# A change to a kernel

A Trainium2 kernel in raw Bass. Each change is traced through the code before it is run; then its result is given, and at the end why.

## The inputs

From the reference program:

~~~python
kernel_name = 'mk_gnn_ffn_d2_gnn_r8_d787f3'
~~~

The reference program's inputs, by name, type and shape:

~~~text
x: float32 [6250, 256]
src: int32 [106250]
dst: int32 [106250]
edge_weight: float32 [106250]
L0_ffn_Wr: float32 [256, 8]
L0_ffn_br: float32 [8]
L0_ffn_ln_g: float32 [8, 256]
L0_ffn_ln_b: float32 [8, 256]
L0_ffn_W1: float32 [8, 256, 1024]
L0_ffn_b1: float32 [8, 1024]
L0_ffn_W2: float32 [8, 1024, 256]
L0_ffn_b2: float32 [8, 256]
L1_gnn_W1: float32 [256, 256]
L1_gnn_b1: float32 [256]
L1_gnn_W2: float32 [256, 256]
L1_gnn_b2: float32 [256]
L1_gnn_gamma: float32 [256]
L1_gnn_beta: float32 [256]
L1_ffn_attention_mask: float32 [8, 1, 1, 512]
L1_ffn_wr: float32 [256, 1]
L1_ffn_br: float32 [1]
L1_ffn_w1: float32 [256, 1024]
L1_ffn_b1: float32 [1024]
L1_ffn_w2: float32 [1024, 256]
L1_ffn_b2: float32 [256]
~~~

## The kernel

This version passes the check below. Parts that the changes do not touch are left out, as marked.

~~~python
import itertools
from contextlib import ExitStack
import concourse.bass as bass
from concourse import mybir
P = 128
ALU = mybir.AluOpType
ACT = mybir.ActivationFunctionType
F32 = mybir.dt.float32
BF16 = mybir.dt.bfloat16
I32 = mybir.dt.int32
I16 = mybir.dt.int16
AX = mybir.AxisListType
FAR = 1.0e6
EPS = 1.0e-5
HALF_EXPONENTS = 0x5F3759DF
IN_RANGE = "computed on the chip from counts, within its range for any input"
class Chain:
    def __init__(self, engine, sem):
        self.engine, self.sem, self.n, self.loop, self.k = engine, sem, 0, None, 0
    def __call__(self, instruction):
        instruction.then_inc(self.sem, 1)
        if self.loop is None:
            self.n += 1
            self.engine.wait_ge(self.sem, self.n)
        else:
            self.k += 1
            it, first, per = self.loop
            self.engine.wait_ge(self.sem, (it - first) * per + (self.n + self.k))
# ... lines 29 to 35 left out
def gnn_program(nc, x, src, dst, edge_weight, Wr, br, ln_g, ln_b, W1, b1, W2, b2,
                gW1, gb1, gW2, gb2, gamma, beta, fwr, fbr, fw1, fb1, fw2, fb2, out):
    N, D = x.shape
    E = src.shape[0]
    NE, H = W1.shape[0], W1.shape[2]
    T = -(-N // P)
# ... lines 42 to 44 left out
    NBLK = -(-E // P)
    TAIL = E - (NBLK - 1) * P
# ... lines 47 to 49 left out
    NI = -(-(NBLK + T - 1) // U) * U
    ROUNDS = NI // U
    assert U == 16
    NIT = -(-NI // P)
    NIP = NIT * P
    NB8 = NI // 8
    NB4 = -(-NBLK // 4)
# ... lines 57 to 62 left out
    CUTS = [32, 60, 88]
    REG = len(CUTS) + 1
# ... lines 65 to 67 left out
    NBS = [b - a for a, b in zip([0] + FIRST, FIRST + [NBLK])]
    BASES = [sum(n + 1 for n in NBS[:k]) * P for k in range(REG)]
    LENGTHS = [b - a for a, b in zip([0] + ENDS_AT, ENDS_AT)]
    MSGS = BASES[-1] + (NBS[-1] + 1) * P
    MSG_PADS = 16 * (REG + 1)
    NB8B = -(-NBLK // 8)
    assert all(f % 4 == 0 for f in FIRST)
    QUADS = [-(-(n + 2 * T - 1) // 4) for n in NBS]
    NQ = sum(QUADS)
    NPR = 2 * NQ
    GROUPS = [-(-2 * q // P) for q in QUADS]
    CH = 7
    NCH = T // CH
    assert CH * NCH == T
# ... lines 82 to 89 left out
    with ExitStack() as ctx:
        def sb(name, shape, dt=F32):
            return ctx.enter_context(nc.sbuf_tensor(name, shape, dt))
        def sem(name):
            return ctx.enter_context(nc.semaphore(name))
        def dram(name, shape, dt=F32):
            return nc.dram_tensor(name, shape, dt).ap()
        raw = dram("edges_as_given", [NBLK, 3, P], I32)
        rec = dram("edge_blocks", [NBLK, 3, P], I32)
        msgs = dram("messages", [MSGS, W])
        item_rows = dram("item_rows", [NIP, P], BF16)
        lines = dram("edge_lines", [2, NBLK + 2, P], I32)
# ... lines 102 to 107 left out
        reg_a = sb("reg_a", [P, NE * KC * H])
        reg_b = sb("reg_b", [P, NE * HC * D])
        tables = sb("tables", [P, 4096 + 2048])
        work = sb("work", [P, WORK])
        small = sb("small", [P, SMALL])
        IOTA = sb("iota", [P, P])
        IDENT = sb("ident", [P, P])
        ONES = sb("ones", [P, P])
        TRI = sb("tri", [P, P])
        TRIB = sb("trib", [P, 3, P], BF16)
        PT = sb("param_t", [P, P])
# ... lines 119 to 125 stand in the diff
        XACC = XACCf.rearrange("p (t d) -> p t d", d=D + 1)
        X = XACC[:, :, 0:D]
        W1B = [reg_a[:, k * KC * H:(k + 1) * KC * H].rearrange("p (c h) -> p c h", c=KC) for k in range(2)]
        XNf = reg_b[:, 0:T * D]
        XN = XNf.rearrange("p (t d) -> p t d", d=D)
# ... lines 131 to 134 left out
        recs = reg_b[:, T * D:T * D + NIT * 3 * P].bitcast(I32).rearrange("p (k a j) -> p k a j", k=NIT, a=3)
        recd = reg_b[:, T * D + NIT * 3 * P:T * D + NIT * 4 * P].bitcast(I32).rearrange("p (k j) -> p k j", j=P)
        ta = reg_a[:, T * (D + 1):]
        DG = ta[:, 0:NIP].rearrange("p (k n) -> p k n", n=P)
        RF = ta[:, NIP:NIP + NIT * 2 * P].rearrange("p (k a j) -> p k a j", k=NIT, a=2)
        CD = work[:, 0:NIP]
        SRCI = tables[:, 0:NIP].bitcast(I32)
        WT = tables[:, NIP:2 * NIP]
        SRCF = tables[:, 2 * NIP:3 * NIP]
        SB = tables[:, 3 * NIP:4 * NIP]
        PIDX = tables[:, 4 * NIP:5 * NIP].bitcast(I32)
        WRW = tables[:, 4 * NIP:4 * NIP + KC * P].rearrange("p (c n) -> p c n", c=KC)
        CSP = tables[:, 5 * NIP:5 * NIP + NPR]
        RELQ = tables[:, 5 * NIP + NPR:5 * NIP + NPR + 32]
        assert 5 * NIP + NPR + 32 <= 6144 and 8 * NB8B <= NIP
        INR, BSRC = tables[:, 0:NIP], tables[:, NIP:2 * NIP].bitcast(I32)
        INSIDE = tables[:, 0:NIP].rearrange("p (k j) -> p k j", j=P)
        SAME = tables[:, 3 * NIP:4 * NIP].rearrange("p (k g) -> p k g", g=P)
        NEXT = tables[:, 4 * NIP + KC * P:4 * NIP + KC * P + (NIT - 1) * 48].rearrange("p (k g) -> p k g", g=48)
        assert T - 1 <= 48 and KC * P + (NIT - 1) * 48 <= NIP
        RC2 = tables[:, NIP:3 * NIP].rearrange("p (k a j) -> p k a j", k=NIT, a=2)
        RC2I = tables[:, NIP:3 * NIP].bitcast(I32).rearrange("p (k a j) -> p k a j", k=NIT, a=2)
        fw1s = tables[:, 4096:4096 + KC * H].rearrange("p (c h) -> p c h", c=KC)
        fw2s = tables[:, 2 * NIP:2 * NIP + HC * D].rearrange("p (c d) -> p c d", d=D)
        assert 2 * NIP + HC * D <= 4096
        ROW_K, ROW_SA, ROW_SB = rows[0:1, 0:NIP], rows[0:1, NIP:NIP + NPR], rows[0:1, NIP + NPR:NIP + 2 * NPR]
        ROW_C, ROW_N, ROW_L = (rows[0:1, a_:a_ + n_] for a_, n_ in
                               ((NIP + 2 * NPR, NI), (NIP + 2 * NPR + NI, NI // 4), (NIP + 2 * NPR + NI + NI // 4, NB4)))
        at = NIP + 2 * NPR + NI + NI // 4 + NB4
        ROW_R, ROW_P = rows[0:1, NIP:2 * NIP], rows[0:1, at:at + T]
        QW = 4 * W
        DS = B2B[0:1, QW:QW + NI].bitcast(I16)
        DS4 = DS.rearrange("p (g a j) -> p g a j", a=2, j=4)
        ROW_W = B2B[0:1, QW + NI:QW + NI + NI // 8].bitcast(I16)
        assert QW + NI + NI // 8 <= NE * D
        assert NIP <= 2 * NPR
# ... lines 171 to 177 left out
        DSTR, SRCR, DSTF, HIB, CMPD, CMPS, PADM, PADR, MASKS, PICK, FIXS = carve(0, EC + 2, EC, EC + 2, EC, EC // 2, EC // 2, W,
                                                                           3 * P, 3 * (EC // 2), 52, 52 * (REG - 1))
        DSTR, SRCR, PADR = DSTR.bitcast(I32), SRCR.bitcast(I32), PADR.bitcast(I32)
# ... lines 181 to 194 left out
        at = U2 * (D + 1)
# ... lines 196 to 206 left out
        at = 5 * NIP + NPR + 32
# ... lines 208 to 212 left out
        CMPB = reg_b[:, T * D + 3 * P:T * D + 3 * P + NIT * NB4].rearrange("p (k g) -> p k g", g=NB4)
        ENDS = reg_b[:, T * D + 3 * P + NIT * NB4:T * D + 3 * P + (NIT + 1) * NB4]
        at = T * D + 3 * P + (NIT + 1) * NB4
        BLKF, BLKT = reg_b[0:1, at:at + NIP], reg_b[0:1, at + NIP:at + 2 * NIP].bitcast(I32)
        assert at + 2 * NIP <= NE * HC * D
# ... lines 218 to 232 left out
        at = 9 * TE + 4 * T
# ... lines 234 to 244 left out
        TII = EQ[:, 0:4 * T].bitcast(I32).rearrange("p (h s t) -> p h s t", h=2, s=2)
# ... lines 246 to 258 left out
        gidx_t, sidx_t = gidx_t.bitcast(I32), sidx_t.bitcast(I32)
# ... lines 260 to 268 left out
        LATER = [ta[:, TAIL_AT + k * (T + 1):TAIL_AT + (k + 1) * (T + 1)] for k in range(2 * REG - 4)]
        STARTS, DELTA = [START1, START2] + LATER[0:REG - 2], [DELTA1] + LATER[REG - 2:]
        assert 24 * P + 8 * T <= TAIL_AT and TAIL_AT + (2 * REG - 4) * (T + 1) <= NE * KC * H - T * (D + 1)
# ... lines 272 to 277 left out
        EPSC, EPSC2, ZEROC, PCOL = sm(1), sm(1), sm(1), sm(1)
# ... lines 279 to 281 left out
        ST, STI, BLF, ENF, NB49, INCL, OFF, KK, DK, TJ = (sm(T + 1) for _ in range(10))
        BSEL, KSL, ATB, ATK, ATC = (sm(NIT) for _ in range(5))
        BLKI = sm(NIT).bitcast(I32)
        STI = STI.bitcast(I32)
# ... lines 286 to 294 left out
        TLI = sm(NE).bitcast(I32)
        SC = sm(24)
# ... lines 297 to 299 left out
        BITS, SOME = CNT[:, 0:77].bitcast(I32).rearrange("p (r k) -> p r k", k=7), START1[:, 0:T]
        MINUS_G, MINUS_F = sm(1), sm(1)
        EDGE = sm(3).bitcast(I32)
        EF, EI = sm(2 + REG), sm(3).bitcast(I32)
        OUT8, SLOT, LASTS, SLOTI = sm(8), sm(NIT), sm(NIT), sm(NIT).bitcast(I32)
        DISORDER = sm(1).bitcast(I32)
        assert taken[0] <= SMALL, taken[0]
        BANKS = 8
        banks = ctx.enter_context(nc.psum_tensor("banks", [P, BANKS * 512], F32))
        ps = [banks[:, k * 512:(k + 1) * 512] for k in range(BANKS)]
        sems = {}
        def z(name):
            if name not in sems:
                sems[name] = ctx.enter_context(nc.semaphore(name))
            return sems[name]
        def nodes(a, c, n=CH):
            return a[c * CH * P:(c * CH + n) * P, :].rearrange("(t p) d -> p t d", p=P)
        def row1(a, n):
            return a.rearrange("(a n) -> a n", a=1).to_broadcast([P, n])
        def table_offsets(engine, at, most):
# ... lines 320 to 325 stand in the diff
        block = ctx.enter_context(nc.Block())
        NORMS = dict(ln0=("a", 0), ln1=("a", 1), ln3=("a", 2))
        def norms(tag, what, c=0):
            which, before = NORMS[tag]
            return z(f"norm_{what}_{which}"), c + before * NCH
        def rows3_out(k, n=None):
            return z(f"rows3_out{k}"), 16 * ((NCH + 2 - k) // 3 if n is None else n)
        def disorder(engine):
            return nc.values_load_multi_w_load_instructions(
                DISORDER[0:1, 0:1], engines=[engine], min_val=0, max_val=E,
                skip_runtime_bounds_check_because=IN_RANGE)[1][0]
        def rows_out(k, before, n=None):
            each = (NCH + 1 - k) // 2
# ... lines 339 to 345 stand in the diff
        RATE = 3
        Q0 = [sum(QUADS[:k]) for k in range(REG + 1)]
        DONE, SUM_FROM = [], {}
        for n in range(NB8):
            q = DONE[-1] if DONE else 0
            k = max(k for k in range(REG) if Q0[k] <= q)
            if k < REG - 1 and n >= max(-(-(FIRST[k] + T - 1) // 8), -(-FIRST[k] * NI // (8 * NBLK)) + 4):
# ... lines 353 to 359 left out
        EARLY = quads_by(NB8 - 1)
# ... lines 361 to 397 left out
        assert (T - 1) * NE + P <= 512 and KC * P <= NIP
# ... lines 399 to 401 left out
        def gathered(tag, g):
            each = [16 * min(4, NBLK - 4 * k) for k in range(NB4)]
# ... lines 404 to 433 left out
        def expert(engine, j):
            return nc.values_load_multi_w_load_instructions(
                etab[0:1, bass.ds(j, 1)], engines=[engine], min_val=0, max_val=NE - 1,
                skip_runtime_bounds_check_because=IN_RANGE)[1][0]
        def per_node(a_, n=NE):
            return a_.rearrange("p (t o) -> p t o", o=1).to_broadcast([P, a_.shape[1], n])
        def per_column(a_, n):
            return a_.rearrange("p (o d) -> p o d", o=1).to_broadcast([P, n, a_.shape[1]])
# ... lines 442 to 444 left out
        def quad_loads(eng, which, q0, n):
            v = table_offsets(which, ROW_SB[:, 2 * q0:2 * (q0 + n)], BASES[-1] // P + NBS[-1] - 1)
# ... lines 447 to 455 left out
        def _(sp):
# ... lines 457 to 471 left out
            sp.dma_start(X[0:LAST, T - 1, :], x[(T - 1) * P:N, :]).then_inc(z(f"x_in{NCH - 1}"), 16)
            full = (NBLK - 1) * P
            for a, arr in enumerate((dst, src, edge_weight.bitcast(I32))):
# ... lines 475 to 477 left out
                sp.dma_start(rec[NBLK - 1:NBLK, a, TAIL:P],
                             PADR[0:1, a * P:a * P + P - TAIL]).then_inc(z("rec_in"), 16)
# ... lines 480 to 482 left out
            for k in range(REG - 1):
                sp.dma_start(msgs[BASES[k] + LENGTHS[k]:BASES[k + 1], :], PADM[:, :]).then_inc(z("msg_pad"), 16)
            at = BASES[-1] + NBS[-1] * P
            sp.dma_start(msgs[BASES[-1] + LENGTHS[-1]:at, :], PADM[0:at - BASES[-1] - LENGTHS[-1], :]).then_inc(z("msg_pad"), 16)
# ... lines 487 to 506 left out
            for n in range(NB8):
# ... lines 508 to 511 left out
                if n in SUM_FROM:
                    sp.wait_ge(z("table_set"), REG + 1)
# ... lines 514 to 522 left out
            for c in range(NCH + 3):
                if c < NCH:
                    sp.wait_ge(z("s_add"), NPR)
# ... lines 526 to 531 left out
            sp.wait_ge(z("x1_out"), 16 * (NCH + 1))
            sp.wait_ge(*norms("ln1", "norm", NCH))
# ... lines 534 to 591 left out
        def _(pool):
# ... lines 593 to 597 left out
            g.iota(PCOL, [[0, 1]], base=0, channel_multiplier=1, **ok).then_inc(z("const"), 1)
# ... lines 599 to 631 left out
            for b in range(NBLK):
# ... lines 633 to 637 left out
                g.indirect_dma_start(msgs, bass.IndirectOffsetOnAxis(ap=PIDX[:, b:b + 1], axis=0),
                                     G[:, u, :], None, bounds_check=BASES[-1] + LENGTHS[-1] - 1, oob_is_err=False
# ... lines 640 to 673 left out
            pool.wait_ge(z("table_set"), REG + 1)
# ... lines 675 to 680 left out
            pool.wait_ge(z("s_add"), NPR)
            pool.wait_ge(z("x1_out"), 16 * (NCH + 1))
# ... lines 683 to 692 left out
            for k in range(2):
                pool.wait_ge(z(f"hidden_out{k}"), 16 * sum(n for j, (_, n) in enumerate(for_tiles) if j % 2 == k))
# ... lines 695 to 697 left out
        def _(act):
            a = nc.scalar
            astep = Chain(act, z("a_step"))
            def ln_std(tag, c, s=0, twice=False, n=1):
                act.wait_ge(*norms(tag, "var", c + n))
                a.activation(SQ[:, s, c * CH:(c + n) * CH], MV[:, s, c * CH:(c + n) * CH, 1], ACT.Sqrt,
                             bias=EPSC2 if twice else EPSC, scale=1.0 + EPS if twice else 1.0
                             ).then_inc(norms(tag, "std")[0], n)
# ... lines 706 to 711 left out
                        between(t)
                ins.then_inc(norms(tag, "norm")[0], 1)
            act.wait_ge(z("edges_f"), 1)
            act.wait_ge(z("small_set"), 1)
# ... lines 716 to 726 stand in the diff
            for k in range(-(-NBLK // 2)):
                pair = range(2 * k, min(2 * k + 2, NBLK))
                bank = ps[k % 3]
                last = act.value_load(ROW_K[:, pair[-1]:pair[-1] + 1], min_val=1, max_val=NI)
                if k % 4 == 0:
# ... lines 732 to 735 left out
                    a.copy(G[:, u0:u0 + n, D + 1], SRCF[:, 2 * k:2 * k + n]).then_inc(z("m_src"), 1)
                act.wait_ge(z("m_mm"), last)
# ... lines 738 to 741 left out
                a.copy(bank[:, 0:2 * D], ZEROC.to_broadcast([P, 2 * D])).then_inc(z("m_zero"), 1)
# ... lines 743 to 776 left out
            def evacuate(t):
# ... lines 778 to 780 left out
                a.copy(XT[:, t % 2, :, :].rearrange("p c n -> p (c n)"), ps[t % 2][:, 0:D]).then_inc(z("tile_xt"), 1)
            inv_root("do", DI)
            for c in range(NCH + 1):
                if c < NCH:
                    ln_std("ln1", c, 0, True)
# ... lines 786 to 796 left out
            ln_std("ln3", 0)
            for c in range(NCH - 1):
                ln_std("ln3", c + 1)
# ... lines 800 to 802 left out
            def transposed(tag, j):
# ... lines 804 to 807 left out
                a.copy(rows_t(j)[:, 0:n * D], bank_tr(j)[:, 0:n * D]).then_inc(z("tile_xt"), 1)
            def send(j):
                r, n = for_tiles[j]
                v = table_offsets(ACT_, ROW_P[:, r:r + n], T - 1)
# ... lines 812 to 819 left out
            def normed5(j):
                r, n = for_tiles[j]
                act.wait_ge(z("norm_scale_a"), 3 * NCH + j + 1)
# ... lines 823 to 834 left out
            def inputs2(j):
# ... lines 836 to 838 left out
                a.copy(XE2[:, :, 0:n * P], ps[bank_f(j)[0]][:, 0:KC * PP].rearrange("p (c n) -> p c n", c=KC)[:, :, 0:n * P]
# ... lines 840 to 904 left out
        def _(v):
# ... lines 906 to 922 left out
            def ln_scale(tag, c, s=0, extra=None, twice=False, plus_one=None, chunks=1):
                w_ = slice(c * CH, (c + chunks) * CH)
                r, n = RS[:, s, w_], NB[:, s, w_]
                v.wait_ge(*norms(tag, "std", c + chunks))
                v.wait_ge(*norms(tag, "var", c + chunks))
                step(v.reciprocal(r, SQ[:, s, w_]))
                if twice:
                    step(v.tensor_scalar(VAR2[:, w_], MV[:, s, w_, 1], 1.0 + EPS, EPS * EPS, ALU.mult, ALU.add))
                    newton(r, T1[:, 0:chunks * CH], VAR2[:, w_], 0.0)
                else:
                    newton(r, T1[:, 0:chunks * CH], MV[:, s, w_, 1], EPS)
                if extra is not None:
                    step(v.tensor_tensor(r, r, extra[:, w_], ALU.mult))
                if plus_one is not None:
                    v.tensor_scalar(plus_one[:, w_], r, 1.0, None, ALU.add)
                v.scalar_tensor_tensor(n, MV[:, s, w_, 0], -1.0, r, ALU.mult, ALU.mult).then_inc(norms(tag, "scale")[0], chunks)
# ... lines 939 to 947 left out
            v.engine_nop().then_inc(z("pads_set"), 1)
# ... lines 949 to 968 left out
            def stats0(c):
                v.wait_ge(z(f"x_in{c}"), 16 * (1 + (c == NCH - 1)))
                ln_stats("ln0", c, lambda i: X[:, c * CH + i, :])
            for b in range(1, T):
                if b > 4:
                    v.wait_ge(z("mask_mm"), b - 4)
                v.tensor_scalar(MASKS[b % 4][0:EP, :], HID[0:EP, :], float(b), None, ALU.is_lt).then_inc(z("mask_set"), 1)
# ... lines 976 to 984 left out
            v.engine_nop().then_inc(z("counted"), 2)
            def attributes(st, nblk, j_of, groups, pair):
# ... lines 987 to 992 left out
                step(v.tensor_scalar(STI[:, 0:T], STI[:, 0:T], 7, None, ALU.arith_shift_right))
# ... lines 994 to 996 left out
                step(v.scalar_tensor_tensor(NB49[:, 0:T], ENF[:, 0:T], 1.0, BLF[:, 0:T], ALU.add, ALU.subtract))
# ... lines 998 to 1005 left out
            def offsets(nblk, j_of, groups):
                step(v.tensor_tensor_scan(INCL[:, 0:T], ONES[:, 0:T], NB49[:, 0:T], 0.0, ALU.mult, ALU.add))
                step(v.tensor_tensor(OFF[:, 0:T], INCL[:, 0:T], NB49[:, 0:T], ALU.subtract))
                step(v.tensor_tensor(KK[:, 0:T], BLF[:, 0:T], OFF[:, 0:T], ALU.subtract))
                step(v.tensor_tensor(DK[:, 0:T - 1], KK[:, 1:T], KK[:, 0:T - 1], ALU.subtract))
# ... lines 1011 to 1021 left out
                step(v.tensor_scalar(ATC[:, w_], j_of[:, w_], INCL[:, T - 1:T], FAR, ALU.is_ge, ALU.mult))
                step(v.tensor_scalar(TJ[:, w_], ATK[:, w_], float(nblk), FAR, ALU.is_ge, ALU.mult))
                step(v.tensor_tensor(ATC[:, w_], ATC[:, w_], TJ[:, w_], ALU.max))
                step(v.tensor_scalar(ATK[:, w_], ATK[:, w_], float(nblk - 1), None, ALU.min))
                step(v.scalar_tensor_tensor(ATC[:, w_], ATB[:, w_], float(P), ATC[:, w_], ALU.mult, ALU.add))
            row_no = [0]
            def to_rows(attr):
                r = row_no[0]
                row_no[0] += 1
                v.tensor_tensor(DG, IDENT[:].rearrange("p (k n) -> p k n", k=1).to_broadcast([P, NIT, P]),
                                attr.rearrange("p (k n) -> p k n", n=1).to_broadcast([P, NIT, P]), ALU.mult
# ... lines 1033 to 1035 left out
            def row_out(ops, to):
                ops(to[:, 0:512], ps[1][0:to.shape[0], 0:512])
                ops(to[:, 512:NIP], ps[2][0:to.shape[0], 0:NIP - 512])
            v.wait_ge(z("totals"), 1)
            step(v.tensor_copy(ST, ps[0][:, 0:T + 1]))
            v.memset(ST[:, 0:1], 0.0)
            step(v.memset(ST[:, T:T + 1], float(E)))
            for _ in attributes(ST, NBLK, J7, NIT, False):
                pass
            step(v.tensor_scalar(BLKI, ATK, 3.0, None, ALU.mult))
            v.engine_nop().then_inc(z("blocks_set"), 1)
            v.tensor_tensor(NBT, ST[:, 1:T + 1], ST[:, 0:T], ALU.subtract)
            v.tensor_copy(BLS, ST[:, 0:T])
            step(v.tensor_copy(DISORDER, ps[0][:, T + 1:T + 2]))
            v.engine_nop().then_inc(z("disorder_set"), 1)
            with v.If(disorder(DVE_) > 0):
                fix = Chain(v, z("fix_step"))
                with v.Fori(0, NBLK) as b_:
                    fix.enter(b_, 0, 11 + REG - 1)
                    v.wait_ge(z("fix_in"), b_ * 64 + 32)
                    v.wait_ge(z("fix_rank"), b_ * 2 + 1)
                    fix(v.tensor_scalar(EI[:, 0:1], EDGE[:, 0:1], 7, None, ALU.arith_shift_right))
# ... lines 1058 to 1063 left out
                    fix(v.tensor_scalar(EF[:, 0:1], EF[:, 0:1], 0.0, FAR, ALU.is_lt, ALU.mult))
                    fix(v.tensor_tensor(EF[:, 1:2], EF[:, 1:2], EF[:, 0:1], ALU.add))
                    fix(v.tensor_scalar(EI[:, 2:3], EDGE[:, 1:2], 7, None, ALU.arith_shift_right))
                    fix(v.tensor_copy(EF[:, 2:3], EI[:, 2:3]))
                    for k in range(REG - 1):
                        fix(v.tensor_scalar(EF[:, 3 + k:4 + k], EF[:, 1:2], float(ENDS_AT[k]), None, ALU.is_lt))
                    v.wait_ge(z("fix_count"), b_ + 1)
                    for k in range(REG - 1):
# ... lines 1072 to 1075 left out
                    fix(v.tensor_scalar(EI[:, 0:1], EI[:, 0:1], 7, None, ALU.arith_shift_right))
                    fix(v.tensor_copy(EF[:, 0:1], EI[:, 0:1]))
                    fix(v.scalar_tensor_tensor(EF[:, 1:2], EF[:, 0:1], float(2 * P), EF[:, 1:2], ALU.mult, ALU.add))
# ... lines 1079 to 1087 left out
            step(v.tensor_tensor(KSL, ATK, KSL, ALU.subtract))
            step(v.tensor_scalar(SLOTI, KSL, 10923.0, None, ALU.mult))
            step(v.tensor_scalar(SLOTI, SLOTI, 16, None, ALU.arith_shift_right))
# ... lines 1091 to 1095 left out
            into(0, float(D))
            to_rows(SLOT)
            step(v.tensor_scalar(BSEL, J7, 1.0, float(P), ALU.add, ALU.mult))
            for k in range(NIT):
                step(v.scalar_tensor_tensor(TJ[:, 0:T - 1], ST[:, 1:T], BSEL[:, k:k + 1], DK[:, 0:T - 1],
                                            ALU.is_lt, ALU.mult, accum_out=LASTS[:, k:k + 1]))
            step(v.tensor_tensor(LASTS, J7, LASTS, ALU.subtract))
# ... lines 1103 to 1105 left out
            into(1, float(D))
            to_rows(KSL)
            stats0(1)
            rows_made()
            v.tensor_copy(ROW_W[:, 0:P], ps[1][0:1, 3:512:4]).then_inc(z("row_used"), 1)
# ... lines 1111 to 1116 stand in the diff
            v.wait_ge(z("row_used"), 8)
            step(v.memset(ROW_K[:, NBLK - 1:NBLK], NI))
            v.engine_nop().then_inc(z("rows_set"), 1)
            full = NBLK // P
            v.wait_ge(z("line_in"), 8 * 16)
# ... lines 1122 to 1126 left out
            v.tensor_tensor(RD, RF[:, :, 0, :], ATC.rearrange("p (k o) -> p k o", o=1).to_broadcast([P, NIT, P]), ALU.subtract
                            ).then_inc(z("rd_set"), 1)
            for k, to in enumerate((SRCF, WT)):
                v.wait_ge(z("rec_t"), k + 1)
                v.tensor_copy(to[:, 0:4 * P], ps[(3, 5)[k]][:, 0:4 * P])
# ... lines 1132 to 1174 stand in the diff
                v.memset(BOHP[k][:, 0, :], 0.0)
                v.memset(BOHP[k][:, 9, :], 0.0)
            v.memset(PAIRS[:, 0:2, :], 0.0)
            step(v.memset(G[:, :, D:D + 1], 1.0))
            def in_columns(a_, n):
                return a_.rearrange("p (j o) -> p j o", o=1).to_broadcast([P, a_.shape[1], n])
            def tile_hots(n):
                step(v.tensor_tensor(BOH8[n % 2][:, 0:8, :], per_column(IOTA[:, 0:T], 8), in_columns(SB[:, 8 * n:8 * n + 8], T),
                                     ALU.is_equal))
                step(v.tensor_tensor(PAIRS[:, 2:10, :], BOHP[n % 2][:, 1:9, :], BOHP[n % 2][:, 0:8, :], ALU.add))
                v.tensor_tensor(FOURS[n % 2], PAIRS[:, 2:10, :], PAIRS[:, 0:8, :], ALU.add).then_inc(z("m_boh"), 1)
            def node_hots(n, h):
                k = 2 * n + h
                if h == 0:
                    v.wait_ge(z(f"row_in{n % 2}"), 16 * (n // 2 + 1))
                if k >= 2:
                    v.wait_ge(z("m_mm"), 4 * (k - 1))
                v.tensor_scalar(OHT[:, 4 * h:4 * h + 4, :].rearrange("p s n -> p (s n)"),
                                ROWB[:, n % 2, 4 * h * P:4 * (h + 1) * P], PCOL, None, ALU.is_equal
                                ).then_inc(z("m_oht"), 4)
            def targets(n):
# ... lines 1196 to 1199 left out
                for k in range(REG - 1):
                    if 8 * n == FIRST[k]:
                        step(v.tensor_tensor(BASE[:, 0:T], BASE[:, 0:T], DELTA[k][:, 0:T], ALU.add))
# ... lines 1203 to 1205 left out
                for k in range(REG - 1):
                    j = FIRST[k] - 8 * n
                    if 0 < j < 8:
                        step(v.tensor_tensor(RANKS[:, j:8, :], RANKS[:, j:8, :], per_column(DELTA[k][:, 0:T], 8 - j), ALU.add))
                        v.wait_ge(z("m_free"), n + 1)
                        step(v.tensor_tensor(BASE[:, 0:T], BASE[:, 0:T], DELTA[k][:, 0:T], ALU.add))
# ... lines 1212 to 1214 left out
                ins = v.tensor_tensor(to, POS, OUT8, ALU.add) if n == NB8B - 1 else v.tensor_copy(to, POS)
                ins.then_inc(z("m_idx"), 1)
            def pair_tables():
# ... lines 1218 to 1222 left out
                for part, (st, nblk) in enumerate(zip(STARTS, NBS)):
                    groups, n, q0 = GROUPS[part], 2 * QUADS[part], sum(QUADS[:part])
                    for _ in attributes(st, nblk, J14, groups, True):
                        yield False
                    if part:
                        step(v.tensor_scalar(ATK[:, 0:groups], ATK[:, 0:groups], float(BASES[part] // P), None, ALU.add))
                    w_ = slice(2 * q0, 2 * q0 + n)
                    for attr, to, scale in ((ATB, ROW_SA[:, w_], float(D + 1)), (ATK, ROW_SB[:, w_], 1.0),
# ... lines 1231 to 1236 left out
                    v.engine_nop().then_inc(z("table_set"), 1)
# ... lines 1238 to 1245 left out
                step(v.tensor_scalar(JUNK[:, 0:T], KEY, COL3[:, 0:1], None, ALU.is_lt, ALU.add, accum_out=COL3[:, 3:4]))
# ... lines 1247 to 1250 left out
                v.tensor_scalar(flat[:, 2 * T:3 * T], PERM, PCOL, None, ALU.mult).then_inc(z("pair_diag"), 1)
# ... lines 1252 to 1254 left out
                step(v.memset(ST[:, 0:1], 0.0))
                step(v.tensor_tensor_scan(ST[:, 1:T + 1], ONES[:, 0:T], bank[:, 0:T], 0.0, ALU.mult, ALU.add))
                step(v.tensor_tensor(BLS, bank[:, T:2 * T], ST[:, 0:T], ALU.subtract))
# ... lines 1258 to 1263 left out
                for _ in attributes(ST, NBLK, J7, NIT, False):
                    yield False
                step(v.tensor_tensor(DK[:, 0:T - 1], TILER[:, 1:T], TILER[:, 0:T - 1], ALU.subtract))
# ... lines 1267 to 1269 left out
                step(v.tensor_scalar(ATT, ATT, TILER[:, 0:1], float(P), ALU.add, ALU.mult))
                step(v.tensor_scalar(ATC, J7, INCL[:, T - 1:T], FAR, ALU.is_ge, ALU.mult))
                step(v.tensor_tensor(ATC, ATC, ATT, ALU.add))
                step(v.tensor_tensor(DK[:, 0:T - 1], BLS[:, 1:T], BLS[:, 0:T - 1], ALU.subtract))
# ... lines 1274 to 1276 left out
                step(v.tensor_scalar(KSL, KSL, BLS[:, 0:1], float(P), ALU.add, ALU.add))
                step(v.scalar_tensor_tensor(BLKI, ATK, float(P), KSL, ALU.mult, ALU.add))
# ... lines 1279 to 1288 left out
                step(v.tensor_scalar(BLKT[:, 0:NI], BLKT[:, 0:NI], 16, None, ALU.arith_shift_right))
                step(v.scalar_tensor_tensor(BLKF[:, 0:NI], BLKT[:, 0:NI], -float(U2), BLKF[:, 0:NI], ALU.mult, ALU.add))
                step(v.tensor_scalar(ROW_C, BLKF[:, 0:NI], float(D + 1), None, ALU.mult))
                yield False
                step(v.tensor_scalar(ENDS[:, 0:P], IOTA[:], 4.0, 3.0, ALU.mult, ALU.add))
                step(v.tensor_scalar(ENDS[:, P:NB4], IOTA[:, 0:NB4 - P], 4.0, 4.0 * P + 3.0, ALU.mult, ALU.add))
                v.tensor_tensor(CMPB, in_columns(ATK[:, 0:NIT], NB4), per_column(ENDS, NIT), ALU.is_le
# ... lines 1296 to 1298 left out
                step(v.tensor_copy(ROW_L, ps[6 + r % 2][0:1, 0:NB4]))
                v.engine_nop().then_inc(z("table_set"), 1)
            def s_relative(q):
                v.wait_ge(*landings(q))
                v.tensor_tensor(relative(q).rearrange("p (k s) -> p k s", s=2),
                                QG[landing(q)][:, :, D + 1].rearrange("p (k s) -> p k s", s=2),
                                in_columns(CSP[:, 2 * q:2 * q + 2], 2), ALU.subtract).then_inc(z("s_rel"), 1)
# ... lines 1306 to 1312 left out
            offs = [None] * NPR
            def s_add(pr):
                v.wait_ge(z("s_mm"), 2 * pr + 2)
                if pr:
                    v.wait_ge(z("s_add"), pr)
                acc = XACCf[:, bass.ds(offs[pr], D + 1)]
                v.tensor_tensor(acc, acc, ps[sum_bank(pr)][:, 0:D + 1], ALU.add).then_inc(z("s_add"), 1)
# ... lines 1320 to 1326 stand in the diff
                if q + ahead(q + 1) < end:
                    s_relative(q + ahead(q + 1))
                s_add(2 * q + 1)
            def ahead(q):
                return 2 if q <= EARLY else 5
            def s_begin(q):
                s_relative(q)
                s_onehots(q)
# ... lines 1335 to 1360 stand in the diff
                yield
                step(v.tensor_tensor(RC2[:, :, 0, :], RC2[:, :, 0, :], in_columns(ATC, P), ALU.subtract))
                v.engine_nop().then_inc(z("rec_f"), NIT)
                yield
                step(v.tensor_scalar(INSIDE, RC2[:, :, 0, :], 0.0, None, ALU.is_ge))
                yield
                step(v.scalar_tensor_tensor(INSIDE, RC2[:, :, 0, :], float(P), INSIDE, ALU.is_lt, ALU.mult))
# ... lines 1368 to 1370 left out
                step(v.tensor_tensor(KSL, ATK, J7, ALU.subtract))
                step(v.tensor_scalar(KSL, KSL, PCOL, None, ALU.add))
# ... lines 1373 to 1375 left out
                v.engine_nop().then_inc(z("merge_set"), 1)
# ... lines 1377 to 1385 left out
            def inv_root(tag, r, y):
                v.engine_nop().then_inc(z(f"{tag}_y"), 1)
# ... lines 1388 to 1390 left out
            def invert(tag, tiles, steps, value):
# ... lines 1392 to 1404 left out
                step(v.tensor_scalar(r, ps[2][:, 0:tiles], 1.0, 0.0, ALU.subtract, ALU.max))
                step(v.tensor_copy(gidx_t[:, 0:tiles], r))
                for h in range(2):
                    ins = v.tensor_scalar(free[:, h:tiles:2], ps[2][:, h:tiles:2], 0.0, SC[:, h:h + 1], ALU.is_equal, ALU.mult)
# ... lines 1409 to 1412 left out
                v.engine_nop().then_inc(z("slots"), 1)
            def places(pos, n):
                step(v.tensor_copy(TII[:, 0, 0:n, :], pos[:, 0:n, :]))
                step(v.tensor_scalar(TII[:, 1, 0:n, :], TII[:, 0, 0:n, :], P - 1, None, ALU.bitwise_and))
                step(v.tensor_scalar(TII[:, 0, 0:n, :], TII[:, 0, 0:n, :], 7, None, ALU.arith_shift_right))
                step(v.tensor_copy(HILO[:, :, 0:n, :], TII[:, :, 0:n, :]))
            def network(**_):
# ... lines 1420 to 1441 left out
                for j in range(MOE_STEPS + 2):
                    if j < MOE_STEPS:
                        es[j] = expert(DVE_, j)
# ... lines 1445 to 1447 left out
            def score_parts():
# ... lines 1449 to 1455 left out
                v.engine_nop().then_inc(z("column_set"), 1)
# ... lines 1457 to 1461 left out
                for t in range(T):
                    if t % CH == 0:
                        v.wait_ge(z(f"x_in{t // CH}"), 16 * (2 + (t // CH == NCH - 1) + CH))
# ... lines 1465 to 1468 left out
            def search_parts():
                for r, (low, bits) in enumerate(SEARCH):
                    for k in range((1 << bits) - 1):
                        ins = v.tensor_scalar(BITS[:, r, k:k + 1], ZEROC.bitcast(I32), (k + 1) << low, None, ALU.bitwise_or)
                    step(ins)
                    yield
                step(v.tensor_scalar(SOME, VAL, 1.0, None, ALU.subtract))
                yield
            v.wait_ge(z("s_add"), NPR)
# ... lines 1478 to 1487 left out
            v.engine_nop().then_inc(z("ln1_y"), 1)
# ... lines 1489 to 1491 left out
            v.wait_ge(*norms("ln1", "scale", NCH))
# ... lines 1493 to 1500 left out
            v.engine_nop().then_inc(z("bsrc_set"), 1)
# ... lines 1502 to 1509 left out
            v.engine_nop().then_inc(z("logits_set"), 1)
# ... lines 1511 to 1587 left out
            v.engine_nop().then_inc(z("experts_set"), 1)
# ... lines 1589 to 1591 left out
            for c in range(NCH):
                v.wait_ge(z(f"x_in{c}"), 16 * (2 + (c == NCH - 1)))
# ... lines 1594 to 1597 left out
            v.wait_ge(*norms("ln3", "scale", NCH))
# ... lines 1599 to 1679 left out
            def residual2(j):
                r, n = for_tiles[j]
                w_ = slice(r, r + n)
                v.wait_ge(z("norm_norm_a"), 3 * NCH + j + 1)
# ... lines 1684 to 1728 left out
            THR, SIGN, KTH, NEED = (SC[:, k:k + 1] for k in range(2, 6))
            CAND, KEEP = SC[:, 6:13], SC[:, 13:20]
            total = count(WV, ZEROC, ALU.is_ge)
            step(v.tensor_scalar(SIGN, total, float(KSEL), None, ALU.is_ge))
            step(v.tensor_scalar(KTH, SIGN, float(2 * KSEL - N - 1), float(N - KSEL + 1), ALU.mult, ALU.add))
# ... lines 1734 to 1737 left out
            for r, (low, bits) in enumerate(SEARCH):
                n = (1 << bits) - 1
                step(v.tensor_tensor(CAND[:, 0:n].bitcast(I32), BITS[:, r, 0:n], THR.bitcast(I32).to_broadcast([P, n]),
# ... lines 1741 to 1745 left out
                step(v.tensor_reduce(SC[:, 20:21], KEEP[:, 0:n], AX.X, ALU.max))
                step(v.tensor_tensor(THR, THR, SC[:, 20:21], ALU.max))
            step(v.tensor_scalar(THR, THR, SIGN, None, ALU.mult))
            total = count(WV, THR, ALU.is_gt)
            step(v.tensor_scalar(NEED, total, -1.0, float(KSEL), ALU.mult, ALU.add))
            step(v.scalar_tensor_tensor(EQ[:, 0:T], WV, THR, VAL, ALU.is_equal, ALU.mult))
            v.engine_nop().then_inc(z("mark_set"), 1)
            v.wait_ge(z("mark_rank"), 1)
            step(v.tensor_copy(SC[0:T, 20:21], ps[1][0:T, 64:65]))
            step(v.tensor_scalar(INC[0:T, 0:T], LESS[0:T, :], SC[0:T, 20:21], None, ALU.mult))
            v.engine_nop().then_inc(z("mark_set"), 1)
            v.wait_ge(z("mark_rank"), 2)
            step(v.scalar_tensor_tensor(RM, ps[0][:, 0:T], NEED, EQ[:, 0:T], ALU.is_lt, ALU.mult))
# ... lines 1759 to 1770 left out
        def _(pe):
# ... lines 1772 to 1779 left out
            def totals(c, at, tag):
# ... lines 1781 to 1785 left out
                else:
                    pe.wait_ge(z("a_step"), T - B_ACT)
                    for k in range(REG - 1):
# ... lines 1789 to 1793 left out
            def rows_of():
# ... lines 1795 to 1801 left out
                pe.matmul(ps[2][:, 0:NIP - 512], ONES[:], d[:, 512:NIP], start=True, stop=True
# ... lines 1803 to 1807 left out
            pe.matmul(ps[6][:, 0:52 * (REG - 1)], ONES[0:1, :], ZERO[0:1, 0:52 * (REG - 1)], start=True, stop=False, skip_group_check=True
                      ).then_inc(z("fix_count"), 1)
            with pe.If(disorder(PE_) > 0):
                pe.matmul(ps[5][:, 0:T], ONES[0:1, :], ST[0:1, 0:T], start=True, stop=False, skip_group_check=True
                          ).then_inc(z("fix_rank"), 1)
                with pe.Fori(0, NBLK) as b_:
# ... lines 1814 to 1817 left out
                    pe.matmul(ps[6][:, 0:52 * (REG - 1)], ONES[:], FIXS, start=False, stop=False, skip_group_check=True
# ... lines 1819 to 1825 left out
            for a_ in range(2):
                for k in range(NIT):
                    n = min(P, NBLK - k * P)
                    src_ = recs[0:n, k, 2, :].bitcast(F32) if a_ else RF[0:n, k, 1, :]
                    bank = ps[((3, 4), (5, 7))[a_][k // 4]]
# ... lines 1831 to 1837 stand in the diff
                if n >= 2:
                    pe.wait_ge(z("m_free"), n - 1)
                bank, hots = ps[3 + n % 2], BOH8[n % 2]
                pe.matmul(bank[:, 0:9 * T], TRIB[:, 0, :], hots[:, :, :].rearrange("p j t -> p (j t)"), start=True, stop=False,
                          skip_group_check=True)
                fours = FOURS[n % 2].rearrange("p j t -> p (j t)")
                pe.matmul(bank[:, T:9 * T], TRIB[:, 2, :], fours, start=False, stop=False, skip_group_check=True)
                pe.matmul(bank[:, 5 * T:9 * T], TRIB[:, 2, :], fours[:, 0:4 * T], start=False, stop=True,
                          skip_group_check=True).then_inc(z("m_rank"), 1)
# ... lines 1847 to 1853 stand in the diff
                    at = nc.s_assert_within(offs[4 + k], 0, 2 * 512 + D, skip_runtime_bounds_check_because=IN_RANGE)
                    pe.matmul(banks[:, bass.ds(at, D)], OHT[:, 4 * h + k, :], XNf[:, bass.ds(offs[k], D)], start=False, stop=True,
                              skip_group_check=True).then_inc(z("m_mm"), 1)
            def sorted_sum(q):
                pe.wait_ge(*hots_made(q))
# ... lines 1859 to 1864 left out
                        b_ = 2 * (pr % 2) + k
                        pe.matmul(ps[sum_bank(pr)][:, 0:D + 1], hots(q)[:, b_, :], QG[landing(q)][:, b_, 0:D + 1],
                                  start=(k == 0), stop=(k == 1)).then_inc(z("s_mm"), 1)
            ranks(0)
# ... lines 1869 to 1877 stand in the diff
                messages(n, 1)
                for q in quads[1:]:
                    sorted_sum(q)
                if n in ROW_AT:
# ... lines 1882 to 1886 left out
                    elif ROWS[r] == "ends":
                        for k in range(NIT):
                            ins = pe.matmul(ps[6 + r % 2][:, 0:NB4], ONES[:], CMPB[:, k, :], start=(k == 0), stop=(k == NIT - 1))
# ... lines 1890 to 1893 left out
            pe.wait_ge(z("m_zero"), 3 + -(-NBLK // 2))
            pe.wait_ge(z("m_free"), NB8B)
# ... lines 1896 to 1914 left out
            def network(**_):
                def transposes(j):
# ... lines 1917 to 1920 left out
                    for k, n in enumerate(MOE_TILES[j]):
# ... lines 1922 to 1936 left out
                def product2(j, e):
                    pe.wait_ge(z("net_gelu"), (j + 1) * HC)
                    for m, n in enumerate(MOE_TILES[j]):
# ... lines 1940 to 1948 left out
                for j in range(MOE_STEPS + 1):
                    if j < MOE_STEPS:
                        es[j] = expert(PE_, j)
# ... lines 1952 to 1964 left out
            def places(i):
                return (pe.value_load(ROW_N[:, i // 4:i // 4 + 1], min_val=1, max_val=NBLK),
                        table_offsets(PE_, ROW_C[:, i:i + 4], (U2 - 1) * (D + 1)))
# ... lines 1968 to 1983 left out
            pe.wait_ge(z("s_add"), NPR)
# ... lines 1985 to 2007 left out
            pe.matmul(ps[0][:, 0:NIP - 512], ONES[:], diag[:, 512:NIP], start=True, stop=True).then_inc(z("side_tr"), 1)
# ... lines 2009 to 2016 left out
            def turned(tag, j):
# ... lines 2018 to 2021 left out
                if tag == "p2" and 0 < j < LAST_J:
                    pe.wait_ge(z("norm_var_a"), 3 * NCH + j)
# ... lines 2024 to 2146 left out
~~~

## The check

Each version is built for the chip and then run in the instruction-level simulator with its race detector on. The run must end, and the outputs must be finite and agree with the reference within bounds. A version can fail by a data race, a semaphore race, a deadlock, NaN or inf, wrong values, a read of memory that it has not written, or a refusal by the build. The simulator fills memory that was never written with NaN and refuses most reads of bytes that still belong to an earlier tile. The race detector takes semaphore waits and drains, with what follows from them, as order. Queue order serves between TensorE's matmuls and transposes, except in the row-tile case below; on another engine it does not order a compute instruction's write after an earlier compute instruction's read, whatever the distance. It also counts as data races, when nothing orders them, two engines on one PSUM bank and 32-partition quadrant, reads included; two matmuls from different row tiles of one tiling mode into one bank and quadrant; and two Pool instructions in which different Q7 cores both read or both write the same 16 partitions, the cores being counted from each operand's start partition. A wait on an engine's compute instruction covers its earlier compute instructions. Most reads of SBUF or PSUM bytes last written under another tensor's name are refused, padding included.

## Change 1, to the kernel above

~~~diff
--- before.py
+++ after.py
@@ -119,7 +119,7 @@
         WRS = sb("wrs", [P, KC, NE])
         B2B = sb("b2_rows", [P, NE * D])
         BRB = sb("brb", [P, NE + 1])
-        rows = sb("rows", [1, NIP + 2 * NPR + NI + NI // 4 + NB4 + T], I16)
+        rows = sb("rows", [1, (NIP + 2 * NPR + NI + NI // 4 + NB4 + T + 1) // 2 * 2], I16)
         etab = sb("etab", [1, NT + 4], I32)
         slot_t = sb("slot_t", [P, 3 * (NT + 2)])
         XACCf = reg_a[:, 0:T * (D + 1)]
@@ -320,6 +320,10 @@
             return nc.values_load_multi_w_load_instructions(
                 at, engines=[engine], min_val=0, max_val=most,
                 skip_runtime_bounds_check_because=IN_RANGE)[1]
+        def table_pairs(engine, at, most):
+            both = table_offsets(engine, at.bitcast(I32), most << 16 | most)
+            return [nc.s_assert_within(one, 0, most, skip_runtime_bounds_check_because=IN_RANGE)
+                    for two in both for one in (two & 0xffff, two >> 16)]
         POOL_ = mybir.EngineType.Pool
         PE_, DVE_, SP_, ACT_ = (mybir.EngineType.PE, mybir.EngineType.DVE, mybir.EngineType.SP,
                                 mybir.EngineType.Activation)
@@ -339,7 +343,6 @@
             return z(f"rows_out{k}"), 16 * (before * each + (each if n is None else n))
         assert EC % 2 == 0
         B_ACT = 5
-        LN_A, LN_B = 3, 5
         CONST = 8
         ROWS = [g * P for g in GROUPS for _ in range(3)] + ["order"] + [min(3, NIT - k) * P for k in range(0, NIT, 3)] + ["ends"]
         ROW_AT = [3 + 4 * k + m for k in range(REG) for m in range(3)] + [4 * REG + m for m in (2, 5, 6, 7, 8)]
@@ -716,11 +719,19 @@
             for b in range(B_ACT, T):
                 astep(a.activation(CMPS[0:EP, :], HIS[0:EP, :], ACT.Sign, bias=SGN[0:EP, b - 1:b], scale=-1.0,
                                    accum_out=CNT[0:EP, 52 + b:53 + b]))
-            for chunks, stds in ((range(0, LN_A), range(0, LN_B)), (range(LN_A, NCH), range(LN_B, NCH))):
-                for c in stds:
-                    ln_std("ln0", c)
+            def rows0(*chunks):
                 for c in chunks:
                     ln_apply("ln0", c, lambda i: X[:, c * CH + i, :], lambda i: XN[:, c * CH + i, :])
+            ln_std("ln0", 0, n=2)
+            rows0(0, 1)
+            ln_std("ln0", 2, n=2)
+            ln_std("ln0", 4)
+            rows0(2, 3)
+            ln_std("ln0", 5, n=2)
+            rows0(4, 5, 6)
+            act.wait_ge(z("starts_set"), 1)
+            for k in range(3):
+                a.copy(ps[k][:, 0:2 * D], ZEROC.to_broadcast([P, 2 * D])).then_inc(z("m_zero"), 1)
             act.wait_ge(z("rec_used"), NIT)
             act.wait_ge(z("rec_in"), 9 * 16)
             act.wait_ge(z("msg_pad"), MSG_PADS)
@@ -1111,6 +1122,7 @@
             v.tensor_copy(ROW_W[:, P:NI // 4], ps[2][0:1, 3:NI - 512:4]).then_inc(z("row_used"), 1)
             to_rows(LASTS)
             stats0(2)
+            ln_scale("ln0", 0, chunks=2)
             rows_made()
             v.tensor_copy(ROW_K[:, 0:512], ps[1][0:1, 0:512]).then_inc(z("row_used"), 1)
             v.tensor_copy(ROW_K[:, 512:NIP], ps[2][0:1, 0:NIP - 512]).then_inc(z("row_used"), 1)
@@ -1132,43 +1144,50 @@
                 ins = v.tensor_copy(to[:, 4 * P:NBLK], ps[(4, 7)[k]][:, 0:NBLK - 4 * P])
             ins.then_inc(z("rec_used"), NIT)
             stats0(4)
-            for c in range(LN_A):
-                ln_scale("ln0", c)
+            ln_scale("ln0", 2, chunks=2)
             stats0(5)
+            ln_scale("ln0", 4)
             stats0(6)
-            for c in range(LN_A, NCH):
-                ln_scale("ln0", c)
             v.wait_ge(z("totals"), 2)
             for k, st in enumerate(STARTS):
                 at = 52 if k == REG - 1 else 104 + 52 * k
                 step(v.tensor_copy(st, ps[0][:, at:at + T + 1]))
+            v.tensor_scalar(SC[:, 23:24], ps[0][:, T + 1:T + 2], 1.0, None, ALU.min).then_inc(z("starts_set"), 1)
+            def edge_counts(k):
+                st = STARTS[k]
                 step(v.tensor_scalar(st[:, B_ACT:T], st[:, B_ACT:T], 0.5, COUNT[k] / 2, ALU.mult, ALU.add))
                 v.memset(st[:, 0:1], 0.0)
                 step(v.memset(st[:, T:T + 1], float(ENDS_AT[k])))
-            step(v.tensor_scalar(SC[:, 23:24], ps[0][:, T + 1:T + 2], 1.0, None, ALU.min))
-            v.memset(banks[:, 0:3 * 512], 0.0).then_inc(z("m_zero"), 3)
-            for k, st in enumerate(STARTS[0:REG - 1]):
-                step(v.tensor_tensor(ST, ps[6][:, 52 * k:52 * k + T + 1], st, ALU.subtract))
-                step(v.scalar_tensor_tensor(st, ST, SC[:, 23:24], st, ALU.mult, ALU.add))
-            for k in range(REG - 1, 0, -1):
-                step(v.tensor_tensor(STARTS[k], STARTS[k], STARTS[k - 1], ALU.subtract))
+                if k < REG - 1:
+                    step(v.tensor_tensor(ST, ps[6][:, 52 * k:52 * k + T + 1], st, ALU.subtract))
+                    step(v.scalar_tensor_tensor(st, ST, SC[:, 23:24], st, ALU.mult, ALU.add))
+            def source_tiles(b0, b1):
+                step(v.tensor_copy(SRCI[:, b0:b1], SRCF[:, b0:b1]))
+                step(v.tensor_scalar(SRCI[:, b0:b1], SRCI[:, b0:b1], 7, None, ALU.arith_shift_right))
+                step(v.tensor_copy(SB[:, b0:b1], SRCI[:, b0:b1]))
+            v.wait_ge(z("starts_set"), 1)
+            edge_counts(0)
             v.tensor_copy(BASE[:, 0:T], START1[:, 0:T])
-            for k in range(REG - 1):
-                step(v.tensor_tensor(DELTA[k][:, 0:T], STARTS[k + 1][:, 0:T], STARTS[k][:, 1:T + 1], ALU.subtract))
-                step(v.tensor_scalar(DELTA[k][:, 0:T], DELTA[k][:, 0:T], float(BASES[k + 1] - BASES[k]), None, ALU.add))
-            v.engine_nop().then_inc(z("starts_set"), 1)
+            ln_scale("ln0", 5, chunks=2)
             v.wait_ge(z("rec_used"), NIT)
-            step(v.tensor_copy(SRCI[:, 0:NBLK], SRCF[:, 0:NBLK]))
-            step(v.tensor_scalar(SRCI[:, 0:NBLK], SRCI[:, 0:NBLK], 7, None, ALU.arith_shift_right))
-            v.memset(SB[:, NBLK:8 * NB8B], -1.0)
-            step(v.tensor_copy(SB[:, 0:NBLK], SRCI[:, 0:NBLK]))
-            step(v.tensor_scalar(SC[:, 21:22], PCOL, float(TAIL), None, ALU.is_lt))
-            last = SB[:, NBLK - 1:NBLK]
-            step(v.scalar_tensor_tensor(last, last, 1.0, SC[:, 21:22], ALU.add, ALU.mult))
-            step(v.tensor_scalar(last, last, 1.0, None, ALU.subtract))
-            step(v.memset(OUT8, 0.0))
-            step(v.memset(OUT8[:, NBLK % 8:8], FAR))
-            step(v.tensor_scalar(OUT8[:, NBLK % 8 - 1:NBLK % 8], SC[:, 21:22], -FAR, FAR, ALU.mult, ALU.add))
+            source_tiles(0, 8 * 3)
+            def later_regions():
+                for k in range(1, REG):
+                    edge_counts(k)
+                for k in range(REG - 1, 0, -1):
+                    step(v.tensor_tensor(STARTS[k], STARTS[k], STARTS[k - 1], ALU.subtract))
+                for k in range(REG - 1):
+                    step(v.tensor_tensor(DELTA[k][:, 0:T], STARTS[k + 1][:, 0:T], STARTS[k][:, 1:T + 1], ALU.subtract))
+                    step(v.tensor_scalar(DELTA[k][:, 0:T], DELTA[k][:, 0:T], float(BASES[k + 1] - BASES[k]), None, ALU.add))
+                v.memset(SB[:, NBLK:8 * NB8B], -1.0)
+                source_tiles(8 * 3, NBLK)
+                step(v.tensor_scalar(SC[:, 21:22], PCOL, float(TAIL), None, ALU.is_lt))
+                last = SB[:, NBLK - 1:NBLK]
+                step(v.scalar_tensor_tensor(last, last, 1.0, SC[:, 21:22], ALU.add, ALU.mult))
+                step(v.tensor_scalar(last, last, 1.0, None, ALU.subtract))
+                step(v.memset(OUT8, 0.0))
+                step(v.memset(OUT8[:, NBLK % 8:8], FAR))
+                step(v.tensor_scalar(OUT8[:, NBLK % 8 - 1:NBLK % 8], SC[:, 21:22], -FAR, FAR, ALU.mult, ALU.add))
             v.wait_ge(z("msg_pad"), MSG_PADS)
             v.wait_ge(z("rec_in"), 9 * 16)
             for k in range(2):
@@ -1320,7 +1339,7 @@
             def s_quad(q, end):
                 if q % 2 == 0 or run_start(q):
                     n = min(4 - 2 * (q % 2), NPR - 2 * q)
-                    offs[2 * q:2 * q + n] = table_offsets(DVE_, ROW_SA[:, 2 * q:2 * q + n], (T - 1) * (D + 1))
+                    offs[2 * q:2 * q + n] = table_pairs(DVE_, ROW_SA[:, 2 * q:2 * q + n], (T - 1) * (D + 1))
                 if q + 1 < end and not by_act(q + 1):
                     s_onehots(q + 1)
                 s_add(2 * q)
@@ -1335,26 +1354,34 @@
                 for k in range(1, ahead(q + 1)):
                     s_relative(q + k)
             tile_hots(0)
-            tile_hots(1)
             side = pair_tables()
             def pull():
                 for _ in range(3):
                     if next(side, False):
                         return True
                 return False
+            node_hots(0, 0)
+            node_hots(0, 1)
             for n in range(NB8):
-                node_hots(n, 0)
-                node_hots(n, 1)
+                halves = iter(((n + 1, 0), (n + 1, 1)) if n + 1 < NB8 else ())
                 if n < NB8B:
                     targets(n)
+                if n == 0:
+                    tile_hots(1)
                 if n + 2 < NB8B:
                     tile_hots(n + 2)
+                if n == 1:
+                    later_regions()
                 if n >= 2:
                     assert pull() == (n in ROW_AT)
                 for q in range(quads_by(n - 1), quads_by(n)):
                     if run_start(q):
                         s_begin(q)
                     s_quad(q, run_end(q))
+                    for of in itertools.islice(halves, 1):
+                        node_hots(*of)
+                for of in halves:
+                    node_hots(*of)
             def merge_parts():
                 v.wait_ge(z("rec_out"), 48 * NIT)
                 step(v.tensor_copy(RC2, RC2I))
@@ -1831,7 +1858,7 @@
                     ins = pe.transpose(bank[:, k % 4 * P:k % 4 * P + n], src_, IDENT[0:n, 0:n])
                 ins.then_inc(z("rec_t"), 1)
             totals("s", 52, "s")
-            pe.wait_ge(z("starts_set"), 1)
+            pe.wait_ge(z("m_zero"), 3)
             pe.wait_ge(z("rec_used"), NIT)
             def ranks(n):
                 pe.wait_ge(z("m_boh"), n + 1)
@@ -1847,7 +1874,7 @@
             def messages(n, h):
                 i0 = 8 * n + 4 * h
                 need = pe.value_load(ROW_W[:, i0 // 4:i0 // 4 + 1], min_val=1, max_val=-(-NBLK // 2))
-                offs = table_offsets(PE_, DS[:, 2 * i0:2 * i0 + 8], (T - 1) * D)
+                offs = table_pairs(PE_, DS[:, 2 * i0:2 * i0 + 8], (T - 1) * D)
                 pe.wait_ge(z("m_oht"), i0 + 4)
                 pe.wait_ge(z("m_zero"), need)
                 for k in range(4):
@@ -1869,9 +1896,12 @@
             pe.wait_ge(*norms("ln0", "norm", NCH))
             pe.wait_ge(z("rows_set"), 1)
             for n in range(NB8):
+                if n == 0:
+                    messages(0, 0)
                 if n + 1 < NB8B:
                     ranks(n + 1)
-                messages(n, 0)
+                if n:
+                    messages(n, 0)
                 quads = range(quads_by(n - 1), quads_by(n))
                 for q in quads[:1]:
                     sorted_sum(q)
~~~

### Trace

1. Hunks in order.
   - `rows`: length rounded up to an even count of int16.
   - `table_pairs`: new helper that loads an int32 and splits it into two offsets.
   - `LN_A, LN_B` removed.
   - ACT: ln0 std and apply regrouped by chunk. It then waits `starts_set` and zeroes banks 0 to 2, with three `m_zero` increments.
   - DVE: `ln_scale("ln0", 0, chunks=2)` moves ahead of `rows_made()`.
   - DVE setup: `starts_set` is now on the `SC[:, 23:24]` write. The memset of the banks is gone. `edge_counts`, `source_tiles` and `later_regions` split the old block.
   - `s_quad` and `messages`: use `table_pairs`.
   - DVE main loop: `tile_hots(1)` moves into trip 0, `later_regions()` into trip 1, and `node_hots` runs one trip ahead.
   - PE: waits `m_zero` 3 in place of `starts_set`; `messages(0, 0)` runs before `ranks(1)`.

2. `table_pairs`. Two int16 offsets share a word, low half first, which matches the order `two & 0xffff, two >> 16`. The bound `(T - 1) * (D + 1)` must stay below 32768 to fit the int16 table, so the packed word is positive. `ROW_SA[:, 2 * q:...]` starts 2q past `NIP`, and `DS[:, 2 * i0:...]` starts at a multiple of 8, so both are 4-byte aligned. A two-offset load bitcasts to one word. The evened width of `rows` serves the bitcast. `table_offsets` returns a list in both uses. Nothing fails here.

3. Is there a cycle between ACT and DVE over ln0?
   - ACT `ln_std("ln0", 0, n=2)` needs var 2, and `rows0(0, 1)` needs scale 2. DVE gives that at `ln_scale("ln0", 0, chunks=2)` after std 2.
   - `ln_std(2, n=2)` needs var 4, and `ln_std(4)` needs var 5. `stats0(4)` stands before `ln_scale("ln0", 2, chunks=2)`, which needs std 4.
   - `rows0(2, 3)` needs scale 4. `ln_scale("ln0", 4)` needs std 5, issued before those rows.
   - `ln_std(5, n=2)` needs var 7 after `stats0(6)`. `ln_scale("ln0", 5, chunks=2)` needs std 7, issued before `rows0(4, 5, 6)`.
   - DVE's wait for `totals` 2 depends on ACT's Sign steps, which come earlier on ACT.
   The counts meet with no cycle.

4. Does ACT zero banks 0 to 2 while another engine uses them? The Trainium skill's PSUM page makes any two engines on one bank and quadrant a collision.
   - DVE's last reads of bank 0 are the `STARTS` copies, then `v.tensor_scalar(SC[:, 23:24], ps[0][...]).then_inc(z("starts_set"), 1)`. Banks 1 and 2 were read earlier by the row copies.
   - ACT waits `starts_set` 1, which covers DVE's earlier instructions.
   - PE waits `m_zero` 3 before `ranks` and the messages.
   - All `m_zero` increments now come from ACT, so no wait is met by mixed sources.
   - `ZEROC` is behind `small_set`, which ACT waited on.
   This closes on `act.wait_ge(z("starts_set"), 1)`.

5. `edge_counts(0)` reads `SC[:, 23:24]` after `v.wait_ge(z("starts_set"), 1)`. `BASE` copies `START1` after its last step. The later subtraction runs k from REG-1 down to 1 and leaves `STARTS[0]` unchanged, so `DELTA` has the old values. Bank 6 is read again inside `later_regions`, in trip 1. PE's next printed use of bank 6 is a row product, first at `ROW_AT[0]` = 3, fed by `pull()` from trip 2 on. The order holds. `pair_tables` is a generator, first advanced in trip 2, so its `STARTS` are complete by then.

6. `node_hots` ahead. `node_hots(n + 1, 0)` has k = 2n+2 and waits `m_mm` 4(2n+1), which PE gives after `messages(n, 0)`. That needs `m_oht` 8n+4, set one trip earlier. `node_hots(n + 1, 1)` waits 8n+8, given after `messages(n, 1)`, whose `m_oht` 8n+8 is also set a trip earlier. For n = 0 both halves are made before the loop. With quads, the first `s_quad` needs only the first `sorted_sum`, issued between the two message halves. At the last trip `halves` is empty. The `messages(0, 0)` move needs only `m_oht` 4, already queued. No deadlock appears.

7. Which columns of `SB` exist when `tile_hots` reads them? `tile_hots(n)` reads `SB[:, 8 * n:8 * n + 8]`. Before the loop, `source_tiles(0, 8 * 3)` writes columns 0 to 23.
   - Before the loop: `tile_hots(0)` reads 0 to 7. Written.
   - Trip 0: `tile_hots(1)` reads 8 to 15, then `tile_hots(n + 2)` = `tile_hots(2)` reads 16 to 23. Written.
   - Trip 1: the order of the lines is `if n + 2 < NB8B: tile_hots(n + 2)`, then `if n == 1: later_regions()`. So `tile_hots(3)` reads 24 to 31, while `source_tiles(8 * 3, NBLK)` sits inside `later_regions()`, which comes after it.

8. Could something else have filled columns 24 to 31? `SB` is `tables[:, 3 * NIP:4 * NIP]`. The old block wrote `SB[:, 0:NBLK]` and the pad in full before the loop, and that write is gone. In the printed setup, `SRCI`, `WT` and `SRCF` fill other slices of `tables`, at 0, NIP and 2·NIP. `SAME` shares the slice but belongs to the merge. `NB8B` is far above 3, since the copies go past 4·P = 512 blocks, so `tile_hots(3)` does run. Whether a carved scratch of the edge setup lies over these bytes is in left-out lines. The pads of that scratch are waited for before `BOHP` and `G` are written, which suggests that scratch is a different buffer. If it is not, the columns hold stale data and the one-hots of blocks 24 to 31 come out wrong.

9. Trip 2 reads `SB[:, 32:40]` through `tile_hots(4)`, after `later_regions()`, so only the one-hots of blocks 24 to 31 are affected. That is still certain on every schedule, because one DVE queue issues both in this order and the read never waits for the later write.

10. Forecast. The bank zeroing, the ln0 regrouping and the paired loads all close. The fault met first is the trip-1 `tile_hots(3)`, which reads `SB` columns 24 to 31 one statement before they are written. On the printed lines this is a read of memory never written, with wrong values as the alternative if old scratch lies there.

Verdict before the run: it reads memory that it has not written, or goes out of bounds (chance of passing: 6 in 100).

### Result

The version read memory that it had not written, or went out of bounds.

~~~text
RuntimeError: Attempt to read data for sbuf tensor tables (id: 8) accessed memory that's uninitialized
~~~

## Trying a fix

Steps 7 to 9 found this fault. The message's tensor `tables` holds `SB`, and trip 1's `tile_hots(3)` reads columns 24 to 31, beyond `source_tiles(0, 8 * 3)`. A repair must supply four groups before the loop; widening it leaves `later_regions()` in its place.

~~~diff
--- before.py
+++ after.py
@@ -1171,5 +1171,5 @@
             ln_scale("ln0", 5, chunks=2)
             v.wait_ge(z("rec_used"), NIT)
-            source_tiles(0, 8 * 3)
+            source_tiles(0, 8 * 4)
             def later_regions():
                 for k in range(1, REG):
@@ -1181,5 +1181,5 @@
                     step(v.tensor_scalar(DELTA[k][:, 0:T], DELTA[k][:, 0:T], float(BASES[k + 1] - BASES[k]), None, ALU.add))
                 v.memset(SB[:, NBLK:8 * NB8B], -1.0)
-                source_tiles(8 * 3, NBLK)
+                source_tiles(8 * 4, NBLK)
                 step(v.tensor_scalar(SC[:, 21:22], PCOL, float(TAIL), None, ALU.is_lt))
                 last = SB[:, NBLK - 1:NBLK]
~~~

Groups 0 to 3 now have their `SB` columns 0 to 31 before the loop, and `tile_hots(4)` in trip 2 follows `later_regions()`, which fills 32 onwards and the pads. The two ranges meet at 32 with no gap or overlap, and no semaphore count changes. The remaining risk is a second fault hidden by the early stop, in left-out uses of bank 6 or in the packed offsets; the printed lines show none. Chance of passing: 88 in 100.

The patched version passed the check.

The run confirms that the boundary at column 32 removes the refusal; it was not run on a chip. The patch cures the fault: `tile_hots(3)` now reads columns written before the loop. It gives up a little of the deferral, eight more columns of `SB` now being made before the loop. Calling `later_regions()` ahead of `tile_hots(n + 2)` in trip 1 would mend it too (not run), so a repair need not supply four groups before the loop, as the text before the run said it must. The two edits were run only together.

## Why change 1 failed

The rule that decides the case, that a version can fail by a read of memory that it has not written, is in the check; the order of read and write is in the code. Before the change, the setup filled `SB` up to `NBLK`, and the pad after it, ahead of the loop, so no lookahead could outrun it.

A chip would be harmed too (not run): the code compares `IOTA` with whatever bytes SBUF holds there, so the one-hots of blocks 24 to 31, and the ranks built on them, would be wrong.

The trace in hindsight. Step 7 decided it, by setting the columns that each trip reads against those written so far. Recounted, steps 7 and 9 hold: columns 24 to 31 are read in trip 1 before they are written, and columns from 32 on are first read by `tile_hots` in trip 2. Step 8 left open whether scratch in left-out lines covered those columns, which would have turned the outcome into wrong values; the word "uninitialized" shows that bytes of the refused read had never been written. The pass of the patched version supports the closings of steps 2 to 6 in the simulator, while nothing about the chip follows from it.

To carry over. When a setup block is split and its later part is moved into a pipelined loop, count the furthest column read by the lookahead (`n + 2`) up to the statement where the deferred part runs, and check that the early part covers it.
